# Group norm, six-head self-attention, projection and residual over sixteen images

A Trainium2 kernel in raw Bass, and a series of changes to it. Each change is traced through the code, then its result is given.

The kernel runs a software pipeline of steps over 16 images: step b attends image b, builds values and late query/key chunks for b+1, normalises and starts query/key for b+2, takes statistics of b+3 and projects b-1. Each step has 24 slots, eight key tiles for each of three head pairs, and each slot has four score units. The tensor engine fills PSUM banks for scores, row maxima, head sums, denominators and one shared bank `extra_ps`; the scalar engine takes exponentials and copies; the vector engine takes maxima, statistics and the PSUM remainders; GPSIMD does SBUF arithmetic; the sync engine issues every DMA. fp16 high and low parts stand in for fp32 operands in the query/key, value and projection matmuls. All ordering across engines comes from explicit counting semaphores, with `extra_filled` and `extra_freed` passing `extra_ps` from one use to the next.

## The inputs

The reference program's inputs, by name, type and shape:

~~~text
x: float32 [16, 192, 32, 32]
L0_conv_qkv_w: float32 [576, 192]
L0_conv_proj_w: float32 [192, 192]
L0_conv_proj_b: float32 [192]
~~~

## The kernel

This version passes the check below.

~~~python
from contextlib import ExitStack
from math import sqrt
import numpy as np
import concourse.bass as bass
from concourse import mybir
F32 = mybir.dt.float32
F16 = mybir.dt.float16
ALU = mybir.AluOpType
ACT = mybir.ActivationFunctionType
AX_X = mybir.AxisListType.X
BATCH = 16
C = 192
H = W = 32
N = H * W
HEADS = 6
D = C // HEADS
GROUPS = 32
GROUP = C // GROUPS
EPS = 1e-5
SCALE = D ** -0.5
P = 128
HALF = 512
HALVES = N // HALF
TILES = N // P
PAIRS = HEADS // 2
SLOTS = PAIRS * TILES
CB = C - P
SCORE_UNITS = 4
SCORE_BANKS = 2
MAX_BANKS = 3
MAX_UNITS = SCORE_UNITS * SLOTS // MAX_BANKS
RING = 4
PAIR_RING = 4
OM = C // 2
STACK = 3 * D
SHIFTED = STACK + 2
SHIFT = 2.0 ** 15
LIMIT = 8192.0
XHAT_MAX = sqrt(GROUP * N)
PROJ_LIMIT = 64.0
LEAD = 12
SHIFT_SLOTS = {5: 1, 13: 2, 21: 0}
STATS_AT = ((16, 1), (16, 3), (17, 1), (17, 3))
AGGREGATE_AT = (20, 2)
MEAN_SLOT, VAR_SLOT = 0, 2
XHAT_AT = ((3, 3), (4, 1), (5, 3), (6, 1), (6, 3), (7, 3), (9, 1), (9, 3))
XLO_SLOTS = (8, 10)
QK_FIRST_SLOTS = (12, 13, 14, 15, 16, 17)
QK_SECOND_SLOTS = (17, 19, 22)
V_SECOND_SLOTS = (14, 15, 18, 20)
V_SLOTS = (7, 8, 11, 14)
QK_SLOTS = (12, 16, 19)
QK_LATE_SLOTS = (3, 4, 6)
PROJ_SLOTS = (17, 18, 20, 22)
EXTRA_SLOTS = (*SHIFT_SLOTS, MEAN_SLOT, VAR_SLOT, *V_SLOTS, *QK_SLOTS, *QK_LATE_SLOTS, *PROJ_SLOTS)
assert len(set(EXTRA_SLOTS)) == len(EXTRA_SLOTS)
STACK_SLOTS = {7: 0, 9: 1, 11: 2}
LOAD_SLOT = 10
PAIR = 2
PAIR_COUNTED = PAIR + 3
PAIRS_A_HEAD = TILES // PAIR
BIAS_SLOT = 9
HEADS_TAKEN = TILES
SUMS_TAKEN = TILES + 4
SUMS_SPREAD = TILES + 5
INVERTED = TILES + 6
INV_SPREAD = TILES + 7
DIVIDED = TILES + 11
MOVED = (23, 22, 22)
COUNT_UNIT, HEADS_UNIT, SUMS_UNIT = 3, 2, 3
STATS = 9
XHAT = 8
LO = 2
MOVE = 16
ATTN_MOVES = 4
STACK_MOVES = 6
class Step:
    def __init__(self, b, at, extras):
        self.b = b
        self.parity = at % 2
        self.attend = 0 <= at < BATCH
        self.follow = 0 <= at + 1 < BATCH
        self.project_in = 0 <= at + 2 < BATCH
        self.take_stats = 0 <= at + 3 < BATCH
        self.tail = 0 <= at - 1 < BATCH
        self.qk_slots = {-2: QK_FIRST_SLOTS, -1: QK_SECOND_SLOTS}.get(at, QK_SLOTS)
        self.v_slots = V_SECOND_SLOTS if at == -1 else V_SLOTS
        self.late = at >= 0 and self.follow
        self.extras = extras
    def extra(self, s):
        if s in SHIFT_SLOTS and (self.follow if SHIFT_SLOTS[s] == 0 else self.attend):
            return "shift", SHIFT_SLOTS[s]
        if self.project_in and s in (MEAN_SLOT, VAR_SLOT):
            return ("mean", 0) if s == MEAN_SLOT else ("var", 0)
        if self.follow and s in self.v_slots:
            return "v", self.v_slots.index(s)
        if self.project_in and s in self.qk_slots:
            return "qk", self.qk_slots.index(s)
        if self.late and s in QK_LATE_SLOTS:
            return "qk", len(QK_SLOTS) + QK_LATE_SLOTS.index(s)
        if self.tail and s in PROJ_SLOTS:
            return "proj", PROJ_SLOTS.index(s)
        return None
    def maxed(self, s):
        if s < SLOTS - LEAD:
            return (self.b, self.parity, s + LEAD) if self.attend else None
        return (self.b + 1, 1 - self.parity, s + LEAD - SLOTS) if self.follow else None
    def shifted(self, pair):
        return (self.b + 1, 1 - self.parity) if pair == 0 else (self.b, self.parity)
    def made(self, i):
        return (self.b + 2, self.parity) if i < len(self.qk_slots) else (self.b + 1, 1 - self.parity)
    def ordinal(self, slot):
        return self.extras + sum(self.extra(s) is not None for s in range(slot))
    def due(self, s, offset, every):
        at = s - offset
        if at % every == 0 and at >= 0 and self.attend:
            return [(self.b, self.parity, at // every)]
        if at % every == 0 and -SLOTS <= at < 0 and self.tail:
            return [(self.b - 1, 1 - self.parity, (at + SLOTS) // every)]
        return []
    def moved(self, s):
        return [x for p in range(PAIRS) for x in self.due(s, MOVED[p], TILES) if x[2] == p]
SPREAD = 4 * HALF // P
SETUP = 19
LOOP_FIRST, LOOP_END = 1, 13
def run_steps(eng, step):
    extras = 0
    for at in range(-3, LOOP_FIRST):
        st = Step(at, at, extras)
        step(st)
        extras = st.ordinal(SLOTS)
    per = Step(LOOP_FIRST, LOOP_FIRST, 0).ordinal(SLOTS)
    with eng.Fori(0, (LOOP_END - LOOP_FIRST) // 2) as i:
        for k in range(2):
            step(Step(2 * i + (LOOP_FIRST + k), LOOP_FIRST + k, 2 * per * i + (extras + per * k)))
    extras += per * (LOOP_END - LOOP_FIRST)
    for at in range(LOOP_END, BATCH + 1):
        st = Step(at, at, extras)
        step(st)
        extras = st.ordinal(SLOTS)
def due(count):
    return not isinstance(count, int) or count > 0
def group_norm_attention(nc, x, qkv_wT, proj_wT, proj_b, group_mean, identity, out):
    with ExitStack() as ctx:
        def sb(name, shape, dt):
            return ctx.enter_context(nc.sbuf_tensor(name, shape, dt))
        def psum(name, shape):
            return ctx.enter_context(nc.psum_tensor(name, shape, F32))
        def sem(name):
            return ctx.enter_context(nc.semaphore(name))
        scores_ps = psum("scores_ps", [P, SCORE_BANKS, HALF])
        max_ps = psum("max_ps", [P, MAX_BANKS, HALF])
        extra_ps = psum("extra_ps", [P, HALF])
        heads_ps = psum("heads_ps", [P, HALF])
        sums_ps = psum("sums_ps", [P, HALF])
        q_stack = sb("q_stack", [P, 2, HEADS, N], F16)
        k_stack = sb("k_stack", [P, 2, HEADS, N], F16)
        v_sb = sb("v_sb", [P, 2, TILES, C], F32)
        probs = sb("probs", [P, 2, RING, N], F32)
        prob_pairs = sb("prob_pairs", [P, 2, PAIR_RING, N], F32)
        xhat_a_hi = sb("xhat_a_hi", [P, 2, N], F16)
        xhat_a_lo = sb("xhat_a_lo", [P, 2, N], F16)
        xhat_b = sb("xhat_b", [P, 2, N], F16)
        xhat = sb("xhat", [P, 2, N], F32)
        x_sb = sb("x_sb", [P, 2, N], F32)
        qk_hi = sb("qk_hi", [P, 3, N], F16)
        qk_lo = sb("qk_lo", [P, 3, N], F16)
        heads_sb = sb("heads_sb", [P, 2, HALF], F32)
        sums_sb = sb("sums_sb", [P, HALF], F32)
        sums_spread = sb("sums_spread", [P, SPREAD], F32)
        inv_spread = sb("inv_spread", [P, SPREAD], F32)
        inv_rows = nc.dram_tensor("inv_rows", (4, HALF), F32, kind="Internal").ap()
        inv_sb = sb("inv_sb", [P, HALF], F32)
        heads_out = sb("heads_out", [P, HALF], F32)
        heads_hi = sb("heads_hi", [P, HALF], F16)
        heads_lo = sb("heads_lo", [P, HALF], F16)
        attn_a_hi = sb("attn_a_hi", [P, N], F16)
        attn_a_lo = sb("attn_a_lo", [P, N], F16)
        attn_b = sb("attn_b", [P, N], F16)
        x_res = sb("x_res", [OM, 2, N], F32)
        w_f32 = prob_pairs[:, 0, 0:2, 0:3 * C]
        wp_f32 = prob_pairs[:, 0, 2:4, 0:C]
        w_abs = prob_pairs[:, 1, 0:2, 0:3 * C]
        wp_abs = prob_pairs[:, 1, 2:4, 0:C]
        w_hi = sb("w_hi", [P, 2, 3 * C], F16)
        w_lo = sb("w_lo", [P, 2, 3 * C], F16)
        wp_hi = sb("wp_hi", [P, 2, C], F16)
        wp_lo = sb("wp_lo", [P, 2, C], F16)
        bias = sb("bias", [OM, 2], F32)
        mean_a = sb("mean_a", [P, 2, P], F32)
        mean_b = sb("mean_b", [CB, 2, P], F32)
        ident = sb("ident", [P, P], F32)
        ones = sb("ones", [P, P], F32)
        l1_max = sb("l1_max", [P, 4], F32)
        unscale = sb("unscale", [P, 4], F32)
        rescale = sb("rescale", [P, 4], F32)
        proj_unscale = sb("proj_unscale", [P, 1], F32)
        exp_scale = sb("exp_scale", [P, 1], F32)
        half_stats = sb("half_stats", [P, 2, HALVES, 6], F32)
        chan_stats = sb("chan_stats", [P, 2, 2], F32)
        neg_mu = sb("neg_mu", [P, 2], F32)
        mu_off = sb("mu_off", [P, 2], F32)
        mu_off2 = sb("mu_off2", [P, 2], F32)
        chan_var = sb("chan_var", [P, 2], F32)
        var_eps = sb("var_eps", [P, 2], F32)
        minus_half = sb("minus_half", [P, 2], F32)
        rstd = sb("rstd", [P, 2], F32)
        neg_mu_rstd = sb("neg_mu_rstd", [P, 2], F32)
        half_max = sb("half_max", [P, 2, TILES, HALVES], F32)
        neg_max = sb("neg_max", [P, 2 * TILES], F32)
        shift_rows = sb("shift_rows", [2 * TILES, 2, P], F16)
        const_loaded = sem("const_loaded")
        setup = sem("setup")
        l1_ready = sem("l1_ready")
        shift_set = sem("shift_set")
        x_loaded = sem("x_loaded")
        stats_step = sem("stats_step")
        halves_seen = sem("halves_seen")
        rstd_step = sem("rstd_step")
        xhat_ready = sem("xhat_ready")
        xlo_ready = sem("xlo_ready")
        max_filled = [sem(f"max_filled{i}") for i in range(MAX_BANKS)]
        max_read = [sem(f"max_read{i}") for i in range(MAX_BANKS)]
        extra_filled = sem("extra_filled")
        extra_freed = sem("extra_freed")
        qk_hi_ready = sem("qk_hi_ready")
        stacked = [sem(f"stacked{p}") for p in range(PAIRS)]
        neg_max_ready = sem("neg_max_ready")
        shift_step = sem("shift_step")
        shift_moved = sem("shift_moved")
        scores_ready = sem("scores_ready")
        probs_ready = sem("probs_ready")
        pairs_added = sem("pairs_added")
        heads_done = sem("heads_done")
        sums_done = sem("sums_done")
        heads_taken = sem("heads_taken")
        sums_taken = sem("sums_taken")
        sums_spread_out = sem("sums_spread_out")
        inverted = sem("inverted")
        inv_gathered = sem("inv_gathered")
        inv_broadcast = sem("inv_broadcast")
        divided = sem("divided")
        heads_hi_ready = sem("heads_hi_ready")
        heads_lo_ready = sem("heads_lo_ready")
        res_seen = sem("res_seen")
        res_biased = sem("res_biased")
        attn_moved = sem("attn_moved")
        res_loaded = sem("res_loaded")
        y_stored = sem("y_stored")
        block = ctx.enter_context(nc.Block())
        @block.sync
        def _(sp):
            sp.dma_start(w_f32[:, 0, :], qkv_wT[0:P, :]).then_inc(const_loaded, MOVE)
            for r in range(2):
                sp.dma_start(w_f32[CB * r:CB * (r + 1), 1, :], qkv_wT[P:C, :]).then_inc(const_loaded, MOVE)
            sp.dma_start(wp_f32[:, 0, :], proj_wT[0:P, :]).then_inc(const_loaded, MOVE)
            for r in range(2):
                sp.dma_start(wp_f32[CB * r:CB * (r + 1), 1, :], proj_wT[P:C, :]).then_inc(const_loaded, MOVE)
            sp.dma_start(bias[:, :], proj_b).then_inc(const_loaded, MOVE)
            sp.dma_start(ident[:, :], identity).then_inc(const_loaded, MOVE)
            sp.dma_start(mean_a[:, 0, :], group_mean[0:P, 0:P]).then_inc(const_loaded, MOVE)
            sp.dma_start(mean_b[:, 0, :], group_mean[P:C, 0:P]).then_inc(const_loaded, MOVE)
            for r in range(2):
                to = slice(CB * r, CB * (r + 1))
                sp.dma_start(mean_a[:, 1, to], group_mean[0:P, P:C]).then_inc(const_loaded, MOVE)
                sp.dma_start(mean_b[:, 1, to], group_mean[P:C, P:C]).then_inc(const_loaded, MOVE)
            def load_x(j):
                sp.dma_start(x_sb[:, 0, :], x[j, 0:P, :]).then_inc(x_loaded, MOVE)
                for r in range(2):
                    sp.dma_start(x_sb[CB * r:CB * (r + 1), 1, :], x[j, P:C, :]).then_inc(x_loaded, MOVE)
            load_x(0)
            sp.sem_inc(y_stored, MOVE)
            def stack_pair(par, p):
                for stack, row, parts in ((q_stack, 2 * D * p, (qk_hi, qk_lo, qk_hi)),
                                          (k_stack, C + 2 * D * p, (qk_hi, qk_hi, qk_lo))):
                    for n, part in enumerate(parts):
                        sp.dma_start(stack[D * n:D * (n + 1), par, 2 * p:2 * p + 2, :],
                                     part[row % P:row % P + 2 * D, row // P, :]).then_inc(stacked[p], MOVE)
            def step(st):
                b = st.b
                for s in range(SLOTS):
                    if s == QK_FIRST_SLOTS[-1] + 1 and not st.follow and st.project_in:
                        sp.wait_ge(extra_freed, st.ordinal(s))
                        for p in range(PAIRS):
                            stack_pair(st.parity, p)
                    if s in STACK_SLOTS and st.late:
                        sp.wait_ge(extra_freed, st.ordinal(QK_LATE_SLOTS[-1]) + 1)
                        stack_pair(1 - st.parity, STACK_SLOTS[s])
                    if s > 0 and st.extra(s - 1) is not None and st.extra(s - 1)[0] == "shift":
                        p = st.extra(s - 1)[1]
                        j, par = st.shifted(p)
                        sp.wait_ge(shift_step, 2 * (PAIRS * j + p + 1))
                        for part in range(2):
                            sp.dma_start(q_stack[STACK + part:STACK + part + 1, par, 2 * p:2 * p + 2, :],
                                         shift_rows[:, part, :]).then_inc(shift_moved, MOVE)
                    for j, par, p in st.due(s, SUMS_SPREAD, TILES):
                        k = PAIRS * j + p
                        sp.wait_ge(sums_taken, k + 1)
                        sp.dma_start(sums_spread[:, :], sums_sb[0:P:D, :]
                                     ).then_inc(sums_spread_out, MOVE)
                    for j, par, p in st.due(s, INV_SPREAD, TILES):
                        k = PAIRS * j + p
                        sp.wait_ge(inverted, k + 1)
                        sp.dma_start(inv_rows[:, :].rearrange("g (q n) -> (g q) n", n=SPREAD),
                                     inv_spread[:, :]).then_inc(inv_gathered, MOVE)
                        sp.wait_ge(inv_gathered, MOVE * (k + 1))
                        sp.dma_start(inv_sb[:, :], inv_rows[:, :].unsqueeze(1).broadcast_to([4, D, HALF])
                                     ).then_inc(inv_broadcast, MOVE)
                    for j, par, p in st.moved(s):
                        if p == 0 and st.tail:
                            sp.wait_ge(extra_freed, st.ordinal(PROJ_SLOTS[-1]) + 1)
                        sp.wait_ge(heads_lo_ready, PAIRS * j + p + 1)
                        for half in range(HALVES):
                            n, rows = slice(HALF * half, HALF * (half + 1)), slice(2 * D * half, 2 * D * (half + 1))
                            for lo, (to, row) in enumerate((((attn_a_hi, 0), (attn_a_lo, 0)),
                                                            ((attn_a_hi, 2 * D), (attn_a_lo, 2 * D)),
                                                            ((attn_b, 0), (attn_b, 2 * D)))[p]):
                                sp.dma_start(to[row:row + 2 * D, n],
                                             (heads_hi, heads_lo)[lo][rows, :]).then_inc(attn_moved, MOVE)
                    if s == 4 and st.tail:
                        sp.wait_ge(y_stored, MOVE * b)
                        sp.dma_start(x_res[:, :, :],
                                     x[b - 1, :, :].rearrange("(t p) n -> p t n", p=OM)).then_inc(res_loaded, MOVE)
                    if s == LOAD_SLOT and st.project_in and not (isinstance(b, int) and b + 3 >= BATCH):
                        sp.wait_ge(xhat_ready, XHAT * (b + 3))
                        load_x(b + 3)
                    if s == SLOTS - 1 and st.tail:
                        sp.wait_ge(extra_freed, st.ordinal(PROJ_SLOTS[-1]) + 1)
                        sp.dma_start(out[b - 1, :, :].rearrange("(t p) n -> p t n", p=OM),
                                     x_res[:, :, :]).then_inc(y_stored, MOVE)
            run_steps(sp, step)
            sp.wait_ge(y_stored, MOVE * (BATCH + 1))
        @block.tensor
        def _(pe):
            pe.wait_ge(setup, 5)
            for i in range(4):
                ps = extra_ps[:, 0:C] if i == 3 else (scores_ps[:, i, 0:C] if i < 2 else max_ps[:, 0, 0:C])
                w = (wp_abs[:, :, :] if i == 3 else w_abs[:, :, C * i:C * (i + 1)])
                pe.matmul(ps, ones[:, :], w[:, 0, :], start=True, stop=False)
                last = pe.matmul(ps, ones[0:CB, :], w[0:CB, 1, :], start=False, stop=True)
            last.then_inc(l1_ready, 1)
            def row_max(st, s, u):
                j, par, s = st.maxed(s)
                p, tile = divmod(s, TILES)
                a, half = divmod(u, 2)
                h = 2 * p + a
                turn, bank = divmod(SCORE_UNITS * s + u, MAX_BANKS)
                g = MAX_UNITS * j + turn
                if tile == 0 and u == 0:
                    pe.wait_ge(stacked[p], MOVE * STACK_MOVES * (j + 1))
                if due(g):
                    pe.wait_ge(max_read[bank], g)
                pe.matmul(max_ps[:, bank, :], q_stack[0:STACK, par, h, P * tile:P * (tile + 1)],
                          k_stack[0:STACK, par, h, HALF * half:HALF * (half + 1)],
                          start=True, stop=True).then_inc(max_filled[bank], 1)
            def fill(st, s, part):
                kind, i = st.extra(s)
                g = st.ordinal(s)
                if part == 0 and due(g):
                    pe.wait_ge(extra_freed, g)
                last = None
                if kind == "shift" and part == 0:
                    pe.wait_ge(neg_max_ready, PAIRS * st.shifted(i)[0] + i + 1)
                    last = pe.transpose(extra_ps[0:2 * TILES, 0:P], neg_max[:, :], ident[:, :])
                elif kind in ("mean", "var") and part == 0:
                    pe.wait_ge(stats_step, STATS * (st.b + 2) + (6 if kind == "mean" else 9))
                    for t in range(2):
                        per_chan = (chan_stats[:, 0, 0:1], chan_stats[0:CB, 1, 0:1]) if kind == "mean" else \
                            (chan_var[:, 0:1], chan_var[0:CB, 1:2])
                        pe.matmul(extra_ps[:, t:t + 1], mean_a[:, t, :], per_chan[0], start=True, stop=False)
                        last = pe.matmul(extra_ps[:, t:t + 1], mean_b[:, t, :], per_chan[1],
                                         start=False, stop=True)
                elif kind == "qk":
                    t, half = divmod(i, 2)
                    j, par = st.made(i)
                    if i == 0 and part == 0:
                        pe.wait_ge(xlo_ready, LO * (j + 1))
                    o, n = slice(P * t, P * (t + 1)), slice(HALF * half, HALF * (half + 1))
                    last = product(part, extra_ps[:, :], w_hi[:, :, o], w_lo[:, :, o], xhat_a_hi[:, par, n],
                                   xhat_a_lo[:, par, n], xhat_b[:, par, n])
                elif kind == "v":
                    par, o = 1 - st.parity, slice(2 * C, 3 * C)
                    n = slice(P * (2 * i + part), P * (2 * i + part + 1))
                    to = extra_ps[:, C * part:C * (part + 1)]
                    pe.matmul(to, xhat_a_hi[:, par, n], w_hi[:, 0, o], start=True, stop=False)
                    pe.matmul(to, xhat_a_hi[:, par, n], w_lo[:, 0, o], start=False, stop=False)
                    pe.matmul(to, xhat_a_lo[:, par, n], w_hi[:, 0, o], start=False, stop=False)
                    pe.matmul(to, xhat_b[:, par, n], w_hi[:, 1, o], start=False, stop=False)
                    second = pe.matmul(to, xhat_b[:, par, n], w_lo[:, 1, o], start=False, stop=True)
                    last = second if part == 1 else None
                elif kind == "proj":
                    t, half = divmod(i, 2)
                    if i == 0 and part == 0:
                        pe.wait_ge(attn_moved, MOVE * ATTN_MOVES * PAIRS * st.b)
                    o, n = slice(OM * t, OM * (t + 1)), slice(HALF * half, HALF * (half + 1))
                    last = product(part, extra_ps[0:OM, :], wp_hi[:, :, o], wp_lo[:, :, o], attn_a_hi[:, n],
                                   attn_a_lo[:, n], attn_b[:, n])
                if last is not None:
                    last.then_inc(extra_filled, 1)
            def product(part, to, hi, lo, a_hi, a_lo, b):
                if part == 0:
                    pe.matmul(to, hi[:, 0, :], a_hi, start=True, stop=False)
                    pe.matmul(to, lo[:, 0, :], a_hi, start=False, stop=False)
                    pe.matmul(to, hi[:, 0, :], a_lo, start=False, stop=False)
                    return None
                pe.matmul(to, hi[:, 1, :], b, start=False, stop=False)
                return pe.matmul(to, lo[:, 1, :], b, start=False, stop=True)
            def score(st, s, u):
                p, tile = divmod(s, TILES)
                a, half = divmod(u, 2)
                h, g = 2 * p + a, SCORE_UNITS * (SLOTS * st.b + s) + u
                if tile == 0 and u == 0:
                    pe.wait_ge(shift_moved, MOVE * 2 * (PAIRS * st.b + p + 1))
                if due(g - SCORE_BANKS + 1):
                    pe.wait_ge(probs_ready, g - SCORE_BANKS + 1)
                pe.matmul(scores_ps[:, u_bank(s, u), :],
                          k_stack[0:SHIFTED, st.parity, h, P * tile:P * (tile + 1)],
                          q_stack[0:SHIFTED, st.parity, h, HALF * half:HALF * (half + 1)],
                          start=True, stop=True).then_inc(scores_ready, 1)
            def weigh(b, par, s):
                p, tile = divmod(s, TILES)
                pe.wait_ge(probs_ready, SCORE_UNITS * (SLOTS * b + s + 1))
                if tile == 0 and due(PAIRS * b + p):
                    pe.wait_ge(heads_taken, PAIRS * b + p)
                for half in range(HALVES):
                    for a in range(2):
                        at, h = D * (2 * half + a), 2 * p + a
                        last = pe.matmul(heads_ps[at:at + D, :],
                                         v_sb[:, par, tile, D * h:D * (h + 1)],
                                         probs[:, a, s % RING, HALF * half:HALF * (half + 1)],
                                         start=(tile == 0), stop=(tile == TILES - 1))
                last.then_inc(heads_done, 1)
            def count(b, q):
                p, at_pair = divmod(q, PAIRS_A_HEAD)
                pe.wait_ge(pairs_added, 2 * (SLOTS // PAIR * b + q + 1))
                if at_pair == 0 and due(PAIRS * b + p):
                    pe.wait_ge(sums_taken, PAIRS * b + p)
                for half in range(HALVES):
                    for a in range(2):
                        at = D * (2 * half + a)
                        last = pe.matmul(sums_ps[at:at + D, :], ones[:, 0:D],
                                         prob_pairs[:, a, q % PAIR_RING, HALF * half:HALF * (half + 1)],
                                         start=(at_pair == 0), stop=(at_pair == PAIRS_A_HEAD - 1))
                last.then_inc(sums_done, 1)
            pe.wait_ge(setup, SETUP)
            pe.wait_ge(shift_set, 1)
            def step(st):
                for s in range(SLOTS):
                    for u in range(SCORE_UNITS):
                        if st.attend:
                            score(st, s, u)
                        if u == 1:
                            if s == 0 and st.tail:
                                weigh(st.b - 1, 1 - st.parity, SLOTS - 1)
                            elif s > 0 and st.attend:
                                weigh(st.b, st.parity, s - 1)
                        if u >= 2 and st.extra(s) is not None:
                            fill(st, s, u - 2)
                        if u == COUNT_UNIT:
                            for j, par, q in st.due(s, PAIR_COUNTED, PAIR):
                                count(j, q)
                        if st.maxed(s) is not None:
                            row_max(st, s, u)
            run_steps(pe, step)
        @block.scalar
        def _(act):
            def take(st, s):
                kind, i = s > 0 and st.extra(s - 1) or (None, 0)
                if kind in ("qk", "v"):
                    g = st.ordinal(s - 1)
                    act.wait_ge(extra_filled, g + 1)
                if kind == "qk":
                    t, half = divmod(i, 2)
                    if i == 0 and due(st.b + 2):
                        for p in range(PAIRS):
                            act.wait_ge(stacked[p], MOVE * STACK_MOVES * (st.b + 2))
                    nc.scalar.copy(qk_hi[:, t, HALF * half:HALF * (half + 1)],
                                   extra_ps[:, :]).then_inc(qk_hi_ready, 1)
                elif kind == "v":
                    nc.scalar.copy(v_sb[:, 1 - st.parity, 2 * i:2 * i + 2, :].rearrange("p t c -> p (t c)"),
                                   extra_ps[:, 0:2 * C]).then_inc(extra_freed, 1)
            def split_heads(st, s):
                for j, par, p in st.due(s, DIVIDED + 1, TILES):
                    k = PAIRS * j + p
                    act.wait_ge(divided, k + 1)
                    if due(k):
                        act.wait_ge(attn_moved, MOVE * ATTN_MOVES * k)
                    nc.scalar.copy(heads_hi[:, :], heads_out[:, :]).then_inc(heads_hi_ready, 1)
            def normalise(st, k):
                t, hi, half = k // 4, k // 2 % 2, k % 2
                if k == 0:
                    act.wait_ge(rstd_step, 2 * (st.b + 3))
                    if due(st.b + 2):
                        act.wait_ge(xlo_ready, LO * (st.b + 2))
                n = slice(HALF * half, HALF * (half + 1))
                to = (xhat[:, t, n], (xhat_a_hi, xhat_b)[t][:, st.parity, n])[hi]
                nc.scalar.activation(to, x_sb[:, t, n], ACT.Identity, bias=neg_mu_rstd[:, t:t + 1],
                                     scale=rstd[:, t:t + 1]).then_inc(xhat_ready, 1)
            def copy_heads(st, s):
                for j, par, p in st.due(s, HEADS_TAKEN, TILES):
                    k = PAIRS * j + p
                    act.wait_ge(heads_done, TILES * (k + 1))
                    if due(k - 1):
                        act.wait_ge(divided, k - 1)
                    nc.scalar.copy(heads_sb[:, (par + p) % 2, :], heads_ps[:, :]).then_inc(heads_taken, 1)
            def copy_sums(st, s):
                for j, par, p in st.due(s, SUMS_TAKEN, TILES):
                    k = PAIRS * j + p
                    act.wait_ge(sums_done, PAIRS_A_HEAD * (k + 1))
                    if due(k):
                        act.wait_ge(sums_spread_out, MOVE * k)
                    nc.scalar.copy(sums_sb[:, :], sums_ps[:, :]).then_inc(sums_taken, 1)
            def between(st, s, u):
                if u == 1:
                    split_heads(st, s)
                if st.project_in and (s, u) in XHAT_AT:
                    normalise(st, XHAT_AT.index((s, u)))
                if u == HEADS_UNIT:
                    copy_heads(st, s)
                if u == SUMS_UNIT:
                    copy_sums(st, s)
            def step(st):
                for s in range(SLOTS):
                    take(st, s)
                    if st.attend:
                        for u in range(SCORE_UNITS):
                            a, half = divmod(u, 2)
                            g = SCORE_UNITS * (SLOTS * st.b + s) + u
                            if u == 0 and due(SLOTS * st.b + s - RING + 1):
                                act.wait_ge(heads_done, SLOTS * st.b + s - RING + 1)
                                act.wait_ge(pairs_added, 2 * (SLOTS // 2 * st.b + (s - RING) // 2 + 1))
                            act.wait_ge(scores_ready, g + 1)
                            nc.scalar.activation(probs[:, a, s % RING, HALF * half:HALF * (half + 1)],
                                                 scores_ps[:, u_bank(s, u), :], ACT.Exp,
                                                 scale=exp_scale[:, 0:1]).then_inc(probs_ready, 1)
                            between(st, s, u)
                    else:
                        for u in range(SCORE_UNITS):
                            between(st, s, u)
            run_steps(act, step)
        @block.gpsimd
        def _(pool):
            nc.gpsimd.memset(k_stack[STACK:SHIFTED, :, :, :], SHIFT).then_inc(shift_set, 1)
            def step(st):
                for s in range(SLOTS):
                    if st.project_in and s == VAR_SLOT:
                        pool.wait_ge(extra_freed, st.ordinal(s) + 1)
                        nc.gpsimd.tensor_tensor(rstd[:, :], var_eps[:, :], minus_half[:, :],
                                                ALU.pow).then_inc(rstd_step, 1)
                        pool.wait_ge(rstd_step, 2 * (st.b + 2) + 1)
                        nc.gpsimd.tensor_tensor(neg_mu_rstd[:, :], neg_mu[:, :], rstd[:, :],
                                                ALU.mult).then_inc(rstd_step, 1)
                    if st.project_in and s == XLO_SLOTS[0]:
                        pool.wait_ge(xhat_ready, XHAT * (st.b + 2) + XHAT // 2)
                        nc.gpsimd.tensor_tensor(xhat_a_lo[:, st.parity, :], xhat[:, 0, :],
                                                xhat_a_hi[:, st.parity, :], ALU.subtract).then_inc(xlo_ready, 1)
                    if st.project_in and s == XLO_SLOTS[1]:
                        pool.wait_ge(xhat_ready, XHAT * (st.b + 3))
                        if st.attend:
                            pool.wait_ge(pairs_added, 2 * (SLOTS // 2 * st.b + s // 2))
                        else:
                            pool.wait_ge(xlo_ready, 2 * (st.b + 2) + 1)
                        nc.gpsimd.tensor_tensor(xhat_b[CB:P, st.parity, :], xhat[CB:P, 1, :],
                                                xhat_b[CB:P, st.parity, :], ALU.subtract).then_inc(xlo_ready, 1)
                        pool.wait_ge(xlo_ready, 2 * (st.b + 3))
                    for j, par, p in st.due(s, DIVIDED, TILES):
                        k = PAIRS * j + p
                        pool.wait_ge(inv_broadcast, MOVE * (k + 1))
                        if due(k):
                            pool.wait_ge(heads_lo_ready, k)
                        nc.gpsimd.tensor_tensor(heads_out[:, :], heads_sb[:, (par + p) % 2, :], inv_sb[:, :],
                                                ALU.mult).then_inc(divided, 1)
                    for j, par, p in st.due(s, DIVIDED + 2, TILES):
                        k = PAIRS * j + p
                        pool.wait_ge(heads_hi_ready, k + 1)
                        nc.gpsimd.tensor_tensor(heads_lo[:, :], heads_out[:, :], heads_hi[:, :],
                                                ALU.subtract).then_inc(heads_lo_ready, 1)
                    if st.tail and s == BIAS_SLOT:
                        pool.wait_ge(res_loaded, MOVE * st.b)
                        pool.sem_inc(res_seen, 1)
                        for t in range(2):
                            nc.gpsimd.tensor_scalar(x_res[:, t, :], x_res[:, t, :], bias[:, t:t + 1], None,
                                                    ALU.add).then_inc(res_biased, 1)
                    if st.attend and s % 2 == 1:
                        j = s // 2
                        for a in range(2):
                            pool.wait_ge(probs_ready, SCORE_UNITS * (SLOTS * st.b + s) + 2 * (a + 1))
                            counted = SLOTS // PAIR * st.b + j - PAIR_RING + 1
                            if a == 0 and due(counted):
                                pool.wait_ge(sums_done, counted)
                            nc.gpsimd.tensor_tensor(prob_pairs[:, a, j % PAIR_RING, :],
                                                    probs[:, a, (s - 1) % RING, :],
                                                    probs[:, a, s % RING, :], ALU.add).then_inc(pairs_added, 1)
            run_steps(pool, step)
        @block.vector
        def _(dve):
            nc.vector.memset(minus_half[:, :], -0.5)
            nc.vector.memset(ones[:, :], 1.0).then_inc(setup, 1)
            dve.wait_ge(const_loaded, MOVE * 14)
            for t in range(2):
                for w, absolute in ((w_f32, w_abs), (wp_f32, wp_abs)):
                    nc.vector.scalar_tensor_tensor(out=absolute[:, t, :], in0=w[:, t, :], scalar=-1.0,
                                                   in1=w[:, t, :], op0=ALU.mult,
                                                   op1=ALU.max).then_inc(setup, 1)
            dve.wait_ge(l1_ready, 1)
            nc.vector.tensor_reduce(l1_max[:, 0:2], scores_ps[:, 0:2, 0:C], AX_X, ALU.max).then_inc(setup, 1)
            nc.vector.tensor_reduce(l1_max[:, 2:3], max_ps[:, 0, 0:C], AX_X, ALU.max).then_inc(setup, 1)
            nc.vector.tensor_reduce(l1_max[:, 3:4], extra_ps[:, 0:C], AX_X, ALU.max).then_inc(setup, 1)
            dve.wait_ge(setup, 8)
            nc.vector.tensor_scalar(unscale[:, 0:3], l1_max[:, 0:3], XHAT_MAX / LIMIT, 1e-30,
                                    ALU.mult, ALU.max).then_inc(setup, 1)
            nc.vector.tensor_scalar(unscale[:, 3:4], l1_max[:, 3:4], 1.0 / PROJ_LIMIT, 1e-30,
                                    ALU.mult, ALU.max).then_inc(setup, 1)
            dve.wait_ge(setup, 10)
            nc.vector.reciprocal(rescale[:, :], unscale[:, :]).then_inc(setup, 1)
            nc.vector.tensor_scalar(exp_scale[:, :], unscale[:, 0:1], unscale[:, 1:2], SCALE,
                                    ALU.mult, ALU.mult)
            nc.vector.tensor_scalar(proj_unscale[:, :], unscale[:, 2:3], unscale[:, 3:4], None, ALU.mult)
            dve.wait_ge(setup, 11)
            for i in range(3):
                sec = slice(C * i, C * (i + 1))
                nc.vector.tensor_scalar(w_f32[:, :, sec], w_f32[:, :, sec], rescale[:, i:i + 1], None,
                                        ALU.mult).then_inc(setup, 1)
            nc.vector.tensor_scalar(wp_f32[:, :, :], wp_f32[:, :, :], rescale[:, 3:4], None,
                                    ALU.mult).then_inc(setup, 1)
            dve.wait_ge(setup, 15)
            nc.vector.tensor_copy(w_hi[:, :, :], w_f32[:, :, :]).then_inc(setup, 1)
            nc.vector.tensor_copy(wp_hi[:, :, :], wp_f32[:, :, :]).then_inc(setup, 1)
            dve.wait_ge(setup, 17)
            nc.vector.tensor_tensor(w_lo[:, :, :], w_f32[:, :, :], w_hi[:, :, :], ALU.subtract).then_inc(setup, 1)
            nc.vector.tensor_tensor(wp_lo[:, :, :], wp_f32[:, :, :], wp_hi[:, :, :],
                                    ALU.subtract).then_inc(setup, 1)
            def half_statistics(st, n):
                t, half = divmod(n, 2)
                if n == 0:
                    dve.wait_ge(x_loaded, MOVE * 3 * (st.b + 4))
                nc.vector.bn_stats(half_stats[:, t, half, :],
                                   x_sb[:, t, HALF * half:HALF * (half + 1)]).then_inc(stats_step, 1)
            def statistics(st):
                dve.wait_ge(stats_step, STATS * (st.b + 3) + 4)
                dve.sem_inc(halves_seen, 1)
                for t in range(2):
                    nc.vector.bn_aggr(chan_stats[:, t, :],
                                      half_stats[:, t, :, :].rearrange("p a b -> p (a b)")).then_inc(stats_step, 1)
            def row_max(st, s, u):
                j, par, s = st.maxed(s)
                p, tile = divmod(s, TILES)
                a, half = divmod(u, 2)
                k = PAIRS * j + p
                turn, bank = divmod(SCORE_UNITS * s + u, MAX_BANKS)
                dve.wait_ge(max_filled[bank], MAX_UNITS * j + turn + 1)
                if tile == 0 and u == 0 and due(k):
                    dve.wait_ge(neg_max_ready, k)
                nc.vector.tensor_reduce(half_max[:, a, tile, half:half + 1], max_ps[:, bank, :], AX_X,
                                        ALU.max).then_inc(max_read[bank], 1)
            def read(st, s):
                kind, i = st.extra(s)
                g = st.ordinal(s)
                if kind == "shift":
                    k = PAIRS * st.shifted(i)[0] + i
                    dve.wait_ge(extra_filled, g + 1)
                    if due(k):
                        dve.wait_ge(shift_moved, MOVE * 2 * k)
                    turned = extra_ps[0:2 * TILES, 0:P]
                    nc.vector.tensor_scalar(shift_rows[:, 0, :], turned, 1.0 / SHIFT, None,
                                            ALU.mult).then_inc(shift_step, 1)
                    dve.wait_ge(shift_step, 2 * k + 1)
                    nc.vector.scalar_tensor_tensor(out=shift_rows[:, 1, :], in0=turned, scalar=1.0 / SHIFT,
                                                   in1=shift_rows[:, 0, :], op0=ALU.mult,
                                                   op1=ALU.subtract).then_inc(shift_step, 1)
                    dve.wait_ge(shift_step, 2 * k + 2)
                    dve.sem_inc(extra_freed, 1)
                elif kind == "mean":
                    j = st.b + 2
                    dve.wait_ge(extra_filled, g + 1)
                    nc.vector.tensor_tensor(mu_off[:, :], chan_stats[:, :, 0], extra_ps[:, 0:2],
                                            ALU.subtract).then_inc(stats_step, 1)
                    nc.vector.tensor_scalar(neg_mu[:, :], extra_ps[:, 0:2], -1.0, None,
                                            ALU.mult).then_inc(extra_freed, 1)
                    dve.wait_ge(stats_step, STATS * j + 7)
                    nc.vector.tensor_tensor(mu_off2[:, :], mu_off[:, :], mu_off[:, :],
                                            ALU.mult).then_inc(stats_step, 1)
                    dve.wait_ge(stats_step, STATS * j + 8)
                    nc.vector.tensor_tensor(chan_var[:, :], chan_stats[:, :, 1], mu_off2[:, :],
                                            ALU.add).then_inc(stats_step, 1)
                elif kind == "var":
                    dve.wait_ge(extra_filled, g + 1)
                    nc.vector.tensor_scalar(var_eps[:, :], extra_ps[:, 0:2], EPS, None,
                                            ALU.add).then_inc(extra_freed, 1)
                elif kind == "proj":
                    t, half = divmod(i, 2)
                    n = slice(HALF * half, HALF * (half + 1))
                    if i == 0:
                        dve.wait_ge(res_biased, 2 * st.b)
                    dve.wait_ge(extra_filled, g + 1)
                    nc.vector.scalar_tensor_tensor(out=x_res[:, t, n], in0=extra_ps[0:OM, :],
                                                   scalar=proj_unscale[0:OM, 0:1], in1=x_res[:, t, n],
                                                   op0=ALU.mult, op1=ALU.add).then_inc(extra_freed, 1)
                elif kind == "qk":
                    t, half = divmod(i, 2)
                    n = slice(HALF * half, HALF * (half + 1))
                    dve.wait_ge(qk_hi_ready, 6 * st.made(i)[0] + i + 1)
                    nc.vector.tensor_tensor(qk_lo[:, t, n], extra_ps[:, :], qk_hi[:, t, n],
                                            ALU.subtract).then_inc(extra_freed, 1)
            def step(st):
                for s in range(SLOTS):
                    for u in range(SCORE_UNITS):
                        if u == 0 and s > 0 and st.extra(s - 1) is not None:
                            read(st, s - 1)
                        if st.take_stats and (s, u) in STATS_AT:
                            half_statistics(st, STATS_AT.index((s, u)))
                        if st.take_stats and (s, u) == AGGREGATE_AT:
                            statistics(st)
                        if st.maxed(s) is not None:
                            row_max(st, s, u)
                    for j, par, p in st.due(s, INVERTED, TILES):
                        k = PAIRS * j + p
                        dve.wait_ge(sums_spread_out, MOVE * (k + 1))
                        if due(k):
                            dve.wait_ge(inv_gathered, MOVE * k)
                        nc.vector.reciprocal(inv_spread[:, :], sums_spread[:, :]).then_inc(inverted, 1)
                    if st.maxed(s) is not None and st.maxed(s)[2] % TILES == TILES - 1:
                        j, par, at = st.maxed(s)
                        for bank in range(MAX_BANKS):
                            dve.wait_ge(max_read[bank], MAX_UNITS * j
                                        + (SCORE_UNITS * (at + 1) - bank + MAX_BANKS - 1) // MAX_BANKS)
                        nc.vector.tensor_reduce(neg_max[:, :],
                                                half_max[:, :, :, :].rearrange("p a t h -> p (a t) h"),
                                                AX_X, ALU.max, negate=True).then_inc(neg_max_ready, 1)
            run_steps(dve, step)
def u_bank(s, u):
    return (SCORE_UNITS * s + u) % SCORE_BANKS
def kernel(x, L0_conv_qkv_w, L0_conv_proj_w, L0_conv_proj_b):
    import concourse.bacc as bacc
    from concourse.bass_utils import run_bass_kernel_spmd
    channel = np.arange(C) // GROUP
    paired = np.arange(C).reshape(PAIRS, 2, D).transpose(0, 2, 1).reshape(C)
    order = np.concatenate([paired, C + paired, np.arange(2 * C, 3 * C)])
    arrays = {
        "x": np.ascontiguousarray(x).reshape(BATCH, C, N),
        "qkv_wT": np.ascontiguousarray(np.asarray(L0_conv_qkv_w).T[:, order]),
        "proj_wT": np.ascontiguousarray(np.asarray(L0_conv_proj_w).T),
        "proj_b": np.ascontiguousarray(np.asarray(L0_conv_proj_b).reshape(2, OM).T),
        "group_mean": np.where(channel[:, None] == channel[None, :], np.float32(1.0 / GROUP), np.float32(0.0)),
        "identity": np.eye(P, dtype=np.float32),
    }
    nc = bacc.Bacc("TRN2", target_bir_lowering=False, num_devices=1)
    ins = [nc.dram_tensor(name, a.shape, mybir.dt.from_np(a.dtype), kind="ExternalInput").ap()
           for name, a in arrays.items()]
    out = nc.dram_tensor("out", (BATCH, C, N), F32, kind="ExternalOutput").ap()
    group_norm_attention(nc, *ins, out)
    r = run_bass_kernel_spmd(nc, [arrays], core_ids=[0])
    return r.results[0]["out"].reshape(BATCH, C, H, W)
~~~

## The check

Each version is built for the chip and then run in the instruction-level simulator with its race detector on. The run must end, and the outputs must be finite and agree with the reference within bounds. A version can fail by a data race (a PSUM bank conflict among them), a semaphore race, a deadlock, NaN or inf, wrong values, a read of memory that it has not written, or a refusal by the build. The simulator fills memory that was never written with NaN and refuses most reads of bytes that still belong to an earlier tile.

## Change 1, to the kernel above

~~~diff
--- before.py
+++ after.py
@@ -55,6 +55,7 @@
 EXTRA_SLOTS = (*SHIFT_SLOTS, MEAN_SLOT, VAR_SLOT, *V_SLOTS, *QK_SLOTS, *QK_LATE_SLOTS, *PROJ_SLOTS)
 assert len(set(EXTRA_SLOTS)) == len(EXTRA_SLOTS)
 STACK_SLOTS = {7: 0, 9: 1, 11: 2}
+QK_READERS = ((0, 1), (0, 2), (1, 2))
 LOAD_SLOT = 10
 PAIR = 2
 PAIR_COUNTED = PAIR + 3
@@ -471,9 +472,9 @@
                     act.wait_ge(extra_filled, g + 1)
                 if kind == "qk":
                     t, half = divmod(i, 2)
-                    if i == 0 and due(st.b + 2):
-                        for p in range(PAIRS):
-                            act.wait_ge(stacked[p], MOVE * STACK_MOVES * (st.b + 2))
+                    if half == 0 and due(st.made(i)[0]):
+                        for p in QK_READERS[t]:
+                            act.wait_ge(stacked[p], MOVE * STACK_MOVES * st.made(i)[0])
                     nc.scalar.copy(qk_hi[:, t, HALF * half:HALF * (half + 1)],
                                    extra_ps[:, :]).then_inc(qk_hi_ready, 1)
                 elif kind == "v":
~~~

The scalar engine's single wait on all `stacked` semaphores at the first qk chunk becomes, at the first half of each `qk_hi` column, a wait on the two pairs in `QK_READERS`, counted by `st.made(i)[0]`. Two things are to be checked: whether `QK_READERS[t]` names every pair whose `stack_pair` copies read column `t`, and whether `st.made(i)[0]` counts exactly the batches already stacked for early and late chunks.

`stack_pair` starts its q rows at `2 * D * p`, which is 0, 64 and 128, and its k rows at `C + 2 * D * p`, which is 192, 256 and 320; `row // P` picks the column. Each slice is 64 rows from a multiple of 64, so none crosses a column. Column 0 feeds pairs 0 and 1, column 1 feeds q of pair 2 and k of pair 0, and column 2 feeds pairs 1 and 2. `QK_READERS` lists exactly these.

One `stack_pair` raises `stacked[p]` by six moves of 16, so 96. Writing batch j needs batches 0 to j-1 copied out, 96 * j. `made` returns `self.b + 2` for early chunks 0 and 2 and `self.b + 1` for late chunk 4. In step 0, chunk 4 belongs to batch 1 and awaits 96, raised by the stacking of batch 0 in step -2. Chunks 0 and 2, taken at slots 13 and 20, await 192, raised by the copies at slots 7, 9 and 11. Odd chunks follow their column's awaited half on the scalar queue, and `qk_lo` follows `qk_hi_ready`.

Verdict: it passes the check.

Result: the version passed the check.

## Change 2, to the kernel above

~~~diff
--- before.py
+++ after.py
@@ -178,6 +178,7 @@
         attn_a_lo = sb("attn_a_lo", [P, N], F16)
         attn_b = sb("attn_b", [P, N], F16)
         x_res = sb("x_res", [OM, 2, N], F32)
+        projected = sb("projected", [OM, 2, HALF], F32)
         w_f32 = prob_pairs[:, 0, 0:2, 0:3 * C]
         wp_f32 = prob_pairs[:, 0, 2:4, 0:C]
         w_abs = prob_pairs[:, 1, 0:2, 0:3 * C]
@@ -242,8 +243,8 @@
         divided = sem("divided")
         heads_hi_ready = sem("heads_hi_ready")
         heads_lo_ready = sem("heads_lo_ready")
-        res_seen = sem("res_seen")
-        res_biased = sem("res_biased")
+        proj_taken = sem("proj_taken")
+        residual_added = sem("residual_added")
         attn_moved = sem("attn_moved")
         res_loaded = sem("res_loaded")
         y_stored = sem("y_stored")
@@ -308,8 +309,9 @@
                                      ).then_inc(inv_broadcast, MOVE)
                     for j, par, p in st.moved(s):
                         if p == 0 and st.tail:
-                            sp.wait_ge(extra_freed, st.ordinal(PROJ_SLOTS[-1]) + 1)
-                        sp.wait_ge(heads_lo_ready, PAIRS * j + p + 1)
+                            sp.wait_ge(residual_added, 4 * b)
+                        else:
+                            sp.wait_ge(heads_lo_ready, PAIRS * j + p + 1)
                         for half in range(HALVES):
                             n, rows = slice(HALF * half, HALF * (half + 1)), slice(2 * D * half, 2 * D * (half + 1))
                             for lo, (to, row) in enumerate((((attn_a_hi, 0), (attn_a_lo, 0)),
@@ -325,7 +327,7 @@
                         sp.wait_ge(xhat_ready, XHAT * (b + 3))
                         load_x(b + 3)
                     if s == SLOTS - 1 and st.tail:
-                        sp.wait_ge(extra_freed, st.ordinal(PROJ_SLOTS[-1]) + 1)
+                        sp.wait_ge(residual_added, 4 * b)
                         sp.dma_start(out[b - 1, :, :].rearrange("(t p) n -> p t n", p=OM),
                                      x_res[:, :, :]).then_inc(y_stored, MOVE)
             run_steps(sp, step)
@@ -386,7 +388,7 @@
                     pe.matmul(to, xhat_a_hi[:, par, n], w_lo[:, 0, o], start=False, stop=False)
                     pe.matmul(to, xhat_a_lo[:, par, n], w_hi[:, 0, o], start=False, stop=False)
                     pe.matmul(to, xhat_b[:, par, n], w_hi[:, 1, o], start=False, stop=False)
-                    second = pe.matmul(to, xhat_b[:, par, n], w_lo[:, 1, o], start=False, stop=True)
+                    second = pe.matmul(to, xhat_b[0:CB, par, n], w_lo[0:CB, 1, o], start=False, stop=True)
                     last = second if part == 1 else None
                 elif kind == "proj":
                     t, half = divmod(i, 2)
@@ -404,7 +406,7 @@
                     pe.matmul(to, hi[:, 0, :], a_lo, start=False, stop=False)
                     return None
                 pe.matmul(to, hi[:, 1, :], b, start=False, stop=False)
-                return pe.matmul(to, lo[:, 1, :], b, start=False, stop=True)
+                return pe.matmul(to, lo[0:CB, 1, :], b[0:CB, :], start=False, stop=True)
             def score(st, s, u):
                 p, tile = divmod(s, TILES)
                 a, half = divmod(u, 2)
@@ -466,7 +468,7 @@
         def _(act):
             def take(st, s):
                 kind, i = s > 0 and st.extra(s - 1) or (None, 0)
-                if kind in ("qk", "v"):
+                if kind in ("qk", "v", "proj"):
                     g = st.ordinal(s - 1)
                     act.wait_ge(extra_filled, g + 1)
                 if kind == "qk":
@@ -479,6 +481,14 @@
                 elif kind == "v":
                     nc.scalar.copy(v_sb[:, 1 - st.parity, 2 * i:2 * i + 2, :].rearrange("p t c -> p (t c)"),
                                    extra_ps[:, 0:2 * C]).then_inc(extra_freed, 1)
+                elif kind == "proj":
+                    if i >= 2:
+                        act.wait_ge(residual_added, 4 * (st.b - 1) + i - 1)
+                    elif i == 0:
+                        act.wait_ge(res_loaded, MOVE * st.b)
+                    nc.scalar.activation(projected[:, i % 2, :], extra_ps[0:OM, :], ACT.Identity,
+                                         bias=bias[:, i // 2:i // 2 + 1], scale=proj_unscale[0:OM, 0:1]
+                                         ).then_inc(extra_freed, 1)
             def split_heads(st, s):
                 for j, par, p in st.due(s, DIVIDED + 1, TILES):
                     k = PAIRS * j + p
@@ -575,12 +585,15 @@
                         pool.wait_ge(heads_hi_ready, k + 1)
                         nc.gpsimd.tensor_tensor(heads_lo[:, :], heads_out[:, :], heads_hi[:, :],
                                                 ALU.subtract).then_inc(heads_lo_ready, 1)
-                    if st.tail and s == BIAS_SLOT:
-                        pool.wait_ge(res_loaded, MOVE * st.b)
-                        pool.sem_inc(res_seen, 1)
-                        for t in range(2):
-                            nc.gpsimd.tensor_scalar(x_res[:, t, :], x_res[:, t, :], bias[:, t:t + 1], None,
-                                                    ALU.add).then_inc(res_biased, 1)
+                    if st.tail and s - 1 in PROJ_SLOTS:
+                        i = PROJ_SLOTS.index(s - 1)
+                        t, half = divmod(i, 2)
+                        pool.wait_ge(extra_freed, st.ordinal(s - 1) + 1)
+                        if i == 0:
+                            pool.wait_ge(res_loaded, MOVE * st.b)
+                        n = slice(HALF * half, HALF * (half + 1))
+                        nc.gpsimd.tensor_tensor(x_res[:, t, n], projected[:, i % 2, :], x_res[:, t, n],
+                                                ALU.add).then_inc(residual_added, 1)
                     if st.attend and s % 2 == 1:
                         j = s // 2
                         for a in range(2):
@@ -687,15 +700,6 @@
                     dve.wait_ge(extra_filled, g + 1)
                     nc.vector.tensor_scalar(var_eps[:, :], extra_ps[:, 0:2], EPS, None,
                                             ALU.add).then_inc(extra_freed, 1)
-                elif kind == "proj":
-                    t, half = divmod(i, 2)
-                    n = slice(HALF * half, HALF * (half + 1))
-                    if i == 0:
-                        dve.wait_ge(res_biased, 2 * st.b)
-                    dve.wait_ge(extra_filled, g + 1)
-                    nc.vector.scalar_tensor_tensor(out=x_res[:, t, n], in0=extra_ps[0:OM, :],
-                                                   scalar=proj_unscale[0:OM, 0:1], in1=x_res[:, t, n],
-                                                   op0=ALU.mult, op1=ALU.add).then_inc(extra_freed, 1)
                 elif kind == "qk":
                     t, half = divmod(i, 2)
                     n = slice(HALF * half, HALF * (half + 1))
~~~

The projection's scaling and bias move to the scalar engine through a two-slot `projected` buffer, GPSIMD adds the residual, and the closing low-weight matmuls read only `CB` partitions. Two things are to be checked: whether `residual_added` at `4 * b` also orders pair 0's `heads_lo` write before its move, and whether each `projected` slot is added into `x_res` before the scalar engine rewrites it.

Pair 0 moves at slot 23. `sp.wait_ge(residual_added, 4 * b)` ends with GPSIMD's fourth add of the step, also at slot 23, while `heads_lo` of pair 0 is written at slot `DIVIDED + 2` = 21 of the same stream. The Trainium skill's "GPSIMD Engine Reference" says that each core starts an instruction after finishing its share of the one before, and that completion needs all eight cores. The fourth add's increment therefore follows the `heads_lo` write. That add had also waited on `extra_freed` for the last projection, so the matmuls have left `attn_a_hi`, `attn_a_lo` and `attn_b`.

Chunk i writes slot `i % 2`. Chunks 2 and 3 wait for `4 * (st.b - 1) + i - 1`, the first and second adds of this step, which read slots 0 and 1. Chunk 0 waits on `res_loaded`; that load waited on `y_stored`, and the previous store on `residual_added` at 4 * (b - 1), every earlier add. Chunk 1 follows chunk 0 on the scalar queue.

The `CB` slices leave out only a low-by-low product.

Verdict: it passes the check.

Result: the version passed the check.

## Change 3, on top of change 2

~~~diff
--- before.py
+++ after.py
@@ -59,7 +59,6 @@
 PAIR = 2
 PAIR_COUNTED = PAIR + 3
 PAIRS_A_HEAD = TILES // PAIR
-BIAS_SLOT = 9
 HEADS_TAKEN = TILES
 SUMS_TAKEN = TILES + 4
 SUMS_SPREAD = TILES + 5
@@ -468,7 +467,7 @@
         def _(act):
             def take(st, s):
                 kind, i = s > 0 and st.extra(s - 1) or (None, 0)
-                if kind in ("qk", "v", "proj"):
+                if kind in ("qk", "v"):
                     g = st.ordinal(s - 1)
                     act.wait_ge(extra_filled, g + 1)
                 if kind == "qk":
~~~

The unused `BIAS_SLOT` constant goes, and `take` no longer includes "proj" among the kinds that wait on `extra_filled`. Two things are to be checked: whether the remaining waits order the "proj" activation's read of `extra_ps` after the matmuls that fill it, and whether `extra_freed` still rises for a projection only once its `extra_ps` contents have been consumed.

In step 1, slot 17, the tensor engine issues `score` and three projection matmuls at unit 2, then `score` and two more at unit 3. The scalar engine's last wait on it before `take` at slot 18 is `act.wait_ge(scores_ready, g + 1)` for unit 3. Matmuls complete in program order, so this covers the first three projection matmuls and ends at that score. For `i == 0` the one further wait is `act.wait_ge(res_loaded, MOVE * st.b)`, raised by a DMA issued at slot 4. The tensor engine's next instruction, `pe.matmul(to, hi[:, 1, :], b, start=False, stop=False)`, writes partitions 0 to 95 of `extra_ps`, and nothing orders the activation's read of the same partitions after it.

`extra_freed` rises when that activation completes, so it follows a read, yet one of a sum that nothing has made complete; GPSIMD adds it to `x_res`. Deleting `BIAS_SLOT` touches no reader.

The Trainium skill's "PSUM — Partial Sum Buffer" makes two engines in one bank and quadrant a hardware collision, so the unordered read and write of `extra_ps` are a race on the chip too.

Verdict: it fails with a data race.

Result: the version failed with a data race.

~~~text
PsumBankConflict: PSUM bank conflict (core 0): Activation READ(extra_ps) and the earlier PE WRITE(extra_ps) both use PSUM bank 5, partitions 0-31, and nothing orders them: the earlier instruction is PE instruction #889 and engine Activation is only synchronized with PE instructions through #888. Two engines may not access one 2048-byte PSUM bank within the same 32-partition quadrant at the same time, reads included and whether or not their bytes overlap (here partitions 0-95 on PE and 0-95 on Activation): the bank is one single-ported RAM per partition and the hardware does not arbitrate. On trn2 the NEFF runs to completion and NRT reports TRAINIUM_NC_ERROR_TYPE_PSUM_COLLISION (NRT_EXEC_COMPLETED_WITH_ERR, code 1004), a colliding read can return corrupted data and a colliding Activation or DVE write is mostly dropped; measured for every pairing of a PE write, an Activation read or write and a DVE read or write in one block, clean across quadrants and across banks. Order the two with a semaphore wait, or put them on different banks. (neuron-cc's scheduler fences such pairs, in a pass concourse does not run; Tile serializes the accesses to each PSUM bank.)
[cut]
~~~

## Change 4, on top of change 2

~~~diff
--- before.py
+++ after.py
@@ -59,7 +59,6 @@
 PAIR = 2
 PAIR_COUNTED = PAIR + 3
 PAIRS_A_HEAD = TILES // PAIR
-BIAS_SLOT = 9
 HEADS_TAKEN = TILES
 SUMS_TAKEN = TILES + 4
 SUMS_SPREAD = TILES + 5
@@ -309,9 +308,8 @@
                                      ).then_inc(inv_broadcast, MOVE)
                     for j, par, p in st.moved(s):
                         if p == 0 and st.tail:
-                            sp.wait_ge(residual_added, 4 * b)
-                        else:
-                            sp.wait_ge(heads_lo_ready, PAIRS * j + p + 1)
+                            sp.wait_ge(extra_freed, st.ordinal(PROJ_SLOTS[-1]) + 1)
+                        sp.wait_ge(heads_lo_ready, PAIRS * j + p + 1)
                         for half in range(HALVES):
                             n, rows = slice(HALF * half, HALF * (half + 1)), slice(2 * D * half, 2 * D * (half + 1))
                             for lo, (to, row) in enumerate((((attn_a_hi, 0), (attn_a_lo, 0)),
~~~

Before pair 0's attention moves, the sync engine waits on `extra_freed` for the last projection instead of `residual_added`, waits on `heads_lo_ready` for every pair, and `BIAS_SLOT` is deleted. Two things are to be checked: whether `extra_freed` at that count implies that the projection matmuls have finished reading the `attn_*` buffers, and whether `heads_lo_ready` covers both `heads_hi` and `heads_lo` for the pair moved.

Every `fill` first waits until `extra_freed` reaches its own ordinal, so the semaphore rises once per extra, in order, and `st.ordinal(PROJ_SLOTS[-1]) + 1` is the release of projection chunk 3. The scalar engine makes that release with the activation into `projected`, after `act.wait_ge(extra_filled, g + 1)`, and `extra_filled` is raised by the closing matmul of `product`. The Trainium skill's "TensorE: Matmul & The Clock Gate" has matmuls complete in program order, so all reads of `attn_a_hi`, `attn_a_lo` and `attn_b` are over. The residual adds touch only `projected` and `x_res`, which no move writes, and the output store keeps `sp.wait_ge(residual_added, 4 * b)`.

`heads_lo_ready` rises once per pair, on the subtraction into `heads_lo`; pair k brings it to k + 1, the `PAIRS * j + p + 1` awaited. That subtraction follows `pool.wait_ge(heads_hi_ready, k + 1)`, raised by the copy into `heads_hi`, so one count covers both sources. The next copy into `heads_hi` awaits `attn_moved` at 64 per earlier pair, and the next `heads_lo` follows that copy. No line reads `BIAS_SLOT`.

Verdict: it passes the check.

Result: the version passed the check.

## Change 5, to the kernel above

This one passes the check and is taken as given; a later change starts from it.

~~~diff
--- before.py
+++ after.py
@@ -242,7 +242,6 @@
         divided = sem("divided")
         heads_hi_ready = sem("heads_hi_ready")
         heads_lo_ready = sem("heads_lo_ready")
-        res_seen = sem("res_seen")
         res_biased = sem("res_biased")
         attn_moved = sem("attn_moved")
         res_loaded = sem("res_loaded")
@@ -577,7 +576,6 @@
                                                 ALU.subtract).then_inc(heads_lo_ready, 1)
                     if st.tail and s == BIAS_SLOT:
                         pool.wait_ge(res_loaded, MOVE * st.b)
-                        pool.sem_inc(res_seen, 1)
                         for t in range(2):
                             nc.gpsimd.tensor_scalar(x_res[:, t, :], x_res[:, t, :], bias[:, t:t + 1], None,
                                                     ALU.add).then_inc(res_biased, 1)
~~~

## Change 6, on top of change 5

~~~diff
--- before.py
+++ after.py
@@ -242,6 +242,7 @@
         divided = sem("divided")
         heads_hi_ready = sem("heads_hi_ready")
         heads_lo_ready = sem("heads_lo_ready")
+        res_seen = sem("res_seen")
         res_biased = sem("res_biased")
         attn_moved = sem("attn_moved")
         res_loaded = sem("res_loaded")
@@ -308,7 +309,8 @@
                     for j, par, p in st.moved(s):
                         if p == 0 and st.tail:
                             sp.wait_ge(extra_freed, st.ordinal(PROJ_SLOTS[-1]) + 1)
-                        sp.wait_ge(heads_lo_ready, PAIRS * j + p + 1)
+                        else:
+                            sp.wait_ge(heads_lo_ready, PAIRS * j + p + 1)
                         for half in range(HALVES):
                             n, rows = slice(HALF * half, HALF * (half + 1)), slice(2 * D * half, 2 * D * (half + 1))
                             for lo, (to, row) in enumerate((((attn_a_hi, 0), (attn_a_lo, 0)),
~~~

The semaphore `res_seen` is declared again without a user, and pair 0's attention moves in a step with a tail wait on `extra_freed` alone, the others on `heads_lo_ready` alone. Two things are to be checked: whether declaring `res_seen` without any increment or wait is harmless, and whether the `extra_freed` wait orders pair 0's moves after the writes of `heads_hi` and `heads_lo`.

`res_seen = sem("res_seen")` only allocates a semaphore: no engine increments it and none waits on it, so it blocks and orders nothing.

Step 1 is the first step whose pair 0 takes the `st.tail` branch. At slot 23 the sync engine has last asked `heads_lo_ready` for 3, the end of batch 0, at slot 14; pair 0 of batch 1 raises it to 4, and no line of this branch asks for that. `extra_freed` traces back through the vector engine to the matmuls at slot 22, behind `score` unit 3, behind the activation of unit 1 and thereby that of unit 0, whose `pairs_added` wait reaches GPSIMD's adds of slot 19. The scalar engine's `heads_hi` copy at slot 20 precedes that activation, so `heads_hi` is ordered. GPSIMD has no work at slot 20, and its next instruction is the subtraction into `heads_lo` at slot `DIVIDED + 2` = 21, one past the chain.

Pair 0's first copy reads `heads_hi` safely. Its second, from `heads_lo` into `attn_a_lo`, is unordered against that subtraction, a data race on `heads_lo`.

Verdict: it fails with a data race.

Result: the version failed with a data race.

~~~text
RaceCondition: Single-core race (core 0)
READ(heads_lo) without proper synchronization with prior op WRITE(heads_lo) which is Pool instruction #77, but this READ is only synchronized with Pool instructions through #76. The current op is SDMA packets on HWDGE queue of SP (qSPDynamicHW) engines 0,1,2,3,4,5,6,7,8,9,10,11,12,13,14,15 (#126 on engine 0).
Prior Instruction I-8640 :  PL TensorTensor wait:S[heads_hi_ready]>=R[Pool_tmp_8617] out=[dt.float16@heads_lo_set:[[512, 128], [1, 512]]] in=[dt.float32@heads_out_set:[[512, 128], [1, 512]], dt.float16@heads_hi_set:[[512, 128], [1, 512]]] op=AluOpType.subtract  update:S[heads_lo_ready]++1
[cut]
~~~

## Change 7, on top of change 2

~~~diff
--- before.py
+++ after.py
@@ -59,7 +59,6 @@
 PAIR = 2
 PAIR_COUNTED = PAIR + 3
 PAIRS_A_HEAD = TILES // PAIR
-BIAS_SLOT = 9
 HEADS_TAKEN = TILES
 SUMS_TAKEN = TILES + 4
 SUMS_SPREAD = TILES + 5
@@ -406,7 +405,7 @@
                     pe.matmul(to, hi[:, 0, :], a_lo, start=False, stop=False)
                     return None
                 pe.matmul(to, hi[:, 1, :], b, start=False, stop=False)
-                return pe.matmul(to, lo[0:CB, 1, :], b[0:CB, :], start=False, stop=True)
+                return pe.matmul(to, lo[:, 1, :], b, start=False, stop=True)
             def score(st, s, u):
                 p, tile = divmod(s, TILES)
                 a, half = divmod(u, 2)
~~~

The last matmul in `product` again reads all partitions of `lo[:, 1, :]` and `b` instead of the first `CB`, and `BIAS_SLOT` is deleted. Two things are to be checked: whether rows `CB:P` of `w_lo`, `wp_lo`, `xhat_b` and `attn_b` are written and ordered before this matmul, and whether those rows contribute only a valid low-by-low term to the sum.

The setup DMAs load `w_f32[CB * r:CB * (r + 1), 1, :]` and the `wp_f32` counterpart for both `r`, and the vector engine writes `w_lo` and `wp_lo` over all partitions; the tensor engine passes `pe.wait_ge(setup, SETUP)` first. The activation fills all of `xhat_b`, then GPSIMD rewrites rows 64 to 127; chunk 0 awaits `xlo_ready` at `LO * (j + 1)`, both subtractions of the batch. Rows 64 to 127 of `attn_b` come from pair 2's `heads_lo` moves, within the 64 * 3 per batch that chunk 0 of the projection awaits on `attn_moved`. The preceding matmul with `hi[:, 1, :]` already reads every row of `b`.

Rows 64 to 127 repeat the channels of rows 0 to 63: the weights and `x_sb` are loaded twice, and `mean_a` and `mean_b` fill both halves, so both copies share mean and scale. Rows 0 to 63 give low weight times high value; rows 64 to 127 give low weight times low value, the remaining term of the split product. The output partitions and the closing `extra_filled` increment are unchanged, and `BIAS_SLOT` has no reader.

Verdict: it passes the check.

Result: the version passed the check.
